# A change to a kernel

A Trainium2 kernel in raw Bass. Each change is traced through the code before it is run; then its result is given, and at the end why.

## The inputs

From the reference program:

~~~python
kernel_name = 'mk_adaln_d2_jaxref_r4_15f364'
~~~

The reference program's inputs, by name, type and shape:

~~~text
L0_attn_x: float32 [2, 1024, 512]
L0_attn_Wk: float32 [64, 512]
L0_attn_Wv: float32 [64, 512]
L0_attn_Wq: float32 [64, 512]
L0_attn_Wa_w: float32 [64, 512]
L0_attn_Wa_b: float32 [64]
L0_attn_lam: float32 [64]
L0_attn_norm_w: float32 [64]
L0_attn_Wo: float32 [512, 64]
L0_ffn_w_gate_up: float32 [4096, 512]
L0_ffn_w_proj: float32 [512, 2048]
L0_c: float32 [2, 512]
L0_wmod: float32 [512, 3072]
L1_attn_time_decay: float32 [512]
L1_attn_time_first: float32 [512]
L1_attn_time_mix_key: float32 [1, 1, 512]
L1_attn_time_mix_value: float32 [1, 1, 512]
L1_attn_time_mix_receptance: float32 [1, 1, 512]
L1_attn_Wk: float32 [512, 512]
L1_attn_Wv: float32 [512, 512]
L1_attn_Wr: float32 [512, 512]
L1_attn_Wo: float32 [512, 512]
L1_ffn_wq_gate: int32 [1408, 512]
L1_ffn_s_gate: float32 [1408]
L1_ffn_wq_up: int32 [1408, 512]
L1_ffn_s_up: float32 [1408]
L1_ffn_wq_down: int32 [512, 1408]
L1_ffn_s_down: float32 [512]
L1_c: float32 [2, 512]
L1_wmod: float32 [512, 3072]
~~~

## The kernel

This version passes the check below. Parts that the changes do not touch are left out, as marked.

~~~python
from contextlib import ExitStack
import math
import concourse.bass as bass
from concourse import mybir
F32 = mybir.dt.float32
BF16 = mybir.dt.bfloat16
F16 = mybir.dt.float16
I32 = mybir.dt.int32
ALU = mybir.AluOpType
ACT = mybir.ActivationFunctionType
AX = mybir.AxisListType
P = 128
B, S, D = 2, 1024, 512
KD = D // P
NS = 64
TG = 512
NJ = TG // P
NG = B * S // TG
GB = S // TG
NT = B * S // P
NC = S // P
H0 = 2048
H1 = 1408
# ... lines 24 to 33 stand in the diff
CODES = KD * 2 * H1 + M1 * D
CODE_PARTS = 32
ORDER = (0, 2, 1, 3)
SHARED = KD * (TG + 1) + 3 * KD * TG + KD * TG + 4 * KD * P + 8 * TG
PAIRS, DOWN_PAIRS = KD * H0 // D, M0 // 2
# ... lines 39 to 42 left out
WSTEPS = 7
# ... lines 44 to 46 left out
class Count:
# ... lines 48 to 54 left out
    def link(self, ins):
        self.did(ins)
        self.settle()
def at_chunk(scan, name, t):
    return scan[name][t % NC // HC][:, t // NC * HC + t % HC]
def at_group(scan, name, g):
    return scan[name][g % GB][:, g // GB * HC:(g // GB + 1) * HC]
def finish_section(nc, dve, c, keep, n, src, done, mark):
    a, j = SECTIONS[n]
    if j in KIND:
        kind = KIND[j]
        one, scale = (1.0 if kind in (1, 3) else 0.0), (HS if kind >= 2 else 1.0)
        dst = keep["modv"][:, a * 4 + kind].rearrange("p f b -> p (f b)")
        nc.vector.tensor_scalar(dst, src, one, scale, ALU.add, ALU.mult).then_inc(done, 1)
# ... lines 69 to 78 left out
    c.link(nc.vector.tensor_scalar(sgn, val, 0.0, 2.0, ALU.is_ge, ALU.mult))
    c.link(nc.vector.scalar_tensor_tensor(dst, sgn, -1.0, val, ALU.add, ALU.mult))
    c.link(nc.vector.tensor_scalar(dst, dst, 0.25, 0.5 if (a, j) == (1, 2) else 1.0, ALU.max, ALU.mult))
    ins = nc.vector.scalar_tensor_tensor(dst, sgn, -1.0, dst, ALU.add, ALU.mult)
    if (a, j) == (1, 5):
        c.link(ins)
        ins = nc.vector.tensor_tensor(dst, dst, keep["sdown"][:].unsqueeze(2).broadcast_to([P, KD, B]), ALU.mult)
    return ins
def head(nc, dram, keep, scan, sems, whole, ctx):
    def sb(name, shape, dt=F32):
        return ctx.enter_context(nc.sbuf_tensor(name, shape, dt))
    def pb(name, shape, dt=F32):
        return ctx.enter_context(nc.psum_tensor(name, shape, dt))
    def sem(name):
# ... lines 93 to 99 stand in the diff
    scan["LT"][0] = sb("LT", [P, NT // 2, 3, P])[:]
    MS = 3
# ... lines 102 to 124 left out
    state, kept, base, res, w, dw = ([scan[n][:, b] for b in range(B)] for n in ("state", "kept", "base", "res", "w", "dw"))
    err, sur = ([scan[n][:, b:b + 1] for b in range(B)] for n in ("err", "sur"))
    junk = [scan["junk"][:, b] for b in range(B)]
    okt, okp, okrow = lam[:, 0:B * HC], lam[:, NT:NT + 4], lam[0:1, NT + 4:NT + 8]
# ... lines 129 to 138 left out
    py = [pcum[:, 2 * NJ * NS - (B - b) * NS:2 * NJ * NS - (B - b - 1) * NS] for b in range(B)]
# ... lines 140 to 146 left out
    consts, act_steps, c_silu, lam_sig, dve_steps = (
        sem(n) for n in ("consts", "act_steps", "c_silu", "lam_sig", "dve_steps"))
# ... lines 149 to 160 left out
    (resid, res_out, squared, gated, w_ready, y_full, y_out, h_full, h_out, kept_ready, dw_ready, checked) = (
        [sem(f"{n}{b}") for b in range(B)] for n in (
            "resid", "res_out", "squared", "gated", "w_ready", "y_full", "y_out", "h_full", "h_out", "kept_ready",
            "dw_ready", "checked"))
# ... lines 165 to 172 stand in the diff
    def share(h, ops):
        h, n = h - TERNARY_FROM, HALVES - TERNARY_FROM
        return range(max(0, ops * h // n), max(0, min(ops, ops * (h + 1) // n)))
    def ternary_step(n):
        if n == 0:
            return 0, 0
        q, i = divmod(n - 1, WSTEPS)
        if q == PAIRS - 1:
            return q, i + 1
# ... lines 182 to 188 stand in the diff
    def _(sp):
        def load_x(u):
# ... lines 191 to 283 left out
    def _(act):
        def cast(q, i):
# ... lines 286 to 289 left out
            if i < 2:
                kind, dst, scale = ((ACT.Abs, wabs, 2.0), (ACT.Sign, wsgn, 1.0))[i]
                nc.scalar.activation(dst[:, q % 2], wraw[:, q % 2], kind, scale=scale).then_inc(w_cast, 1)
# ... lines 293 to 303 left out
        def squares(u):
# ... lines 305 to 307 left out
            nc.scalar.activation(sq[u % 2][:].rearrange("p j k d -> p j (k d)"), pp[:, :, 0:2 * NS],
                                 ACT.Square).then_inc(sq_ready, 1)
        def gate_tanh(u):
            act.wait_ge(z_ready, u + 1)
            nc.scalar.activation(z[u % 2], z[u % 2], ACT.Tanh, scale=0.5).then_inc(tanh_z, 1)
# ... lines 313 to 338 left out
        nc.scalar.activation(ctmp[:], cT[:], ACT.Tanh, scale=0.5).then_inc(act_steps, 1)
        act.wait_ge(params_in, 16 * 9)
        nc.scalar.activation(lam[:], lam[:], ACT.Exp, scale=-1.0).then_inc(act_steps, 1)
# ... lines 342 to 345 left out
        nc.scalar.activation(junk[0][:, 0, 0:1], ones[:, 0:1], ACT.Exp)
        def inputs(h):
            for u, i in stages(h):
                if 10 <= i < 10 + KD:
                    modulated(u, i - 10)
                elif i == 18:
                    squares(u)
                    gate_tanh(u)
                elif i == 20:
                    alphas(u)
                elif i == 21:
                    exponentials(u, 0)
                    exponentials(u, 1)
                elif i == 25:
                    keep_bt(u)
                if i in (25, 27, 29, 31):
                    transposed(u, (i - 25) // 2)
# ... lines 363 to 365 left out
        def kept_state(n, b):
# ... lines 367 to 369 left out
            nc.scalar.activation(kept[b], state[b][:, n % 2], ACT.Copy, scale=g1[:, b * NC + n:b * NC + n + 1]
                                 ).then_inc(kept_ready[b], 1)
        def surprise(n, r, b):
            src = base[b] if r == 0 else res[b]
            act.wait_ge(res_out[b], n * R + r + 1)
            nc.scalar.activation(junk[b][:, 0], src[:, 1], ACT.Square, accum_out=err[b]).then_inc(squared[b], 1)
            act.wait_ge(squared[b], n * R + r + 1)
            nc.scalar.activation(sur[b], err[b], ACT.Tanh, scale=0.5 / SURPRISE).then_inc(gated[b], 1)
# ... lines 378 to 386 stand in the diff
        def keep_y(n, b):
            for other in range(B):
                act.wait_ge(y_full[other], n + 1)
            nc.scalar.activation(keep["y"][:, b * NC + n], py[b], ACT.Copy).then_inc(y_out[b], 1)
        for h in range(FROM, 0):
            inputs(h)
            casts(h)
        act.wait_ge(ready, 2)
        for n in range(HC):
            for r in range(R):
                for b in range(B):
                    h = 2 * (n * R + r) + b
                    surprise(n, r, b)
                    if (r, b) == (1, 0) and n:
                        keep_y(n - 1, 0)
                        keep_y(n - 1, 1)
# ... lines 403 to 415 stand in the diff
    def _(pe):
        def section(n, part):
            a, j = SECTIONS[n]
            if part == 0:
                pe.wait_ge(wmod_in[n % MS], 16 * (n // MS + 1))
            for f in (2 * part, 2 * part + 1):
                for k in range(KD):
                    mm = nc.tensor.matmul(pcol[n][:, f * B:(f + 1) * B], wmod[:, n % MS, k, f * P:(f + 1) * P],
                                          csilu[:, a, k, :], start=(k == 0), stop=(k == KD - 1))
            if part:
                mm.then_inc(mod_ps, 1)
        def section_row(n):
            a, j = SECTIONS[n]
            pe.wait_ge(wmod_in[n % MS], 16 * (n // MS + 1))
            if n == 2:
                pe.wait_ge(kq_ready, 8)
            else:
                pe.wait_ge(mod_out, n)
            for k in range(KD):
                mm = nc.tensor.matmul(prow, csilu[:, a, k, :], wmod[:, n % MS, k, :], start=(k == 0), stop=(k == KD - 1))
            mm.then_inc(mod_row, 1)
        def section_columns(n):
            pe.wait_ge(mod_kept, n - 1)
            for f in range(KD):
                mm = nc.tensor.transpose(pcol[n][:, f * B:(f + 1) * B], wmod[0:B, n % MS, 0, f * P:(f + 1) * P], ident[0:B, 0:B])
            mm.then_inc(mod_ps, 1)
# ... lines 442 to 517 left out
        def inputs(h):
            for u, i in stages(h):
                if 10 <= i < 10 + KD:
                    feature_major(u, i - 10)
                elif 14 <= i < 14 + NJ:
                    projection(u, i - 14)
                elif i == 20:
                    cumulated(u, 0)
                    cumulated(u, 1)
                elif i in (25, 27, 29, 31):
                    transposes(u, (i - 25) // 2)
                elif i in (26, 28, 30, 32):
                    products(u, (i - 26) // 2)
# ... lines 531 to 535 left out
        def residual(n, r, b):
# ... lines 537 to 540 left out
            else:
                if r == 1:
                    pe.wait_ge(l_out, ORDER.index(t // NJ) * NJ + n % NJ + 1)
                pe.wait_ge(w_ready[b], n * R + r)
            if n or r:
                pe.wait_ge(res_out[b], n * R + r)
# ... lines 547 to 553 left out
        def states(n, b):
            pe.wait_ge(w_ready[b], n * R + R)
            if n % NJ == 0:
                pe.wait_ge(bt_kept, ORDER.index((b * NC + n) // NJ) + 1)
            if n:
                pe.wait_ge(h_out[b], n + 1)
            nc.tensor.matmul(ph[b], at_chunk(scan, "bt", b * NC + n), w[b][:, (n * R + REFINE) % 2], start=True, stop=True).then_inc(h_full[b], 1)
        def outputs(n, b):
            t = b * NC + n
# ... lines 563 to 567 left out
            nc.tensor.matmul(py[b], at_chunk(scan, "LT", t)[:, 2], w[b][:, (n * R + REFINE) % 2], start=True, stop=False)
            nc.tensor.matmul(py[b], at_chunk(scan, "kqT", t)[:, 2], state[b][:, n % 2], start=False, stop=True).then_inc(y_full[b], 1)
        for h in range(FROM, 0):
            means(h)
            inputs(h)
        pe.wait_ge(ready, 2)
        for n in range(HC):
            for r in range(R):
                for b in range(B):
                    h = 2 * (n * R + r) + b
                    residual(n, r, b)
                    means(h)
                    inputs(h)
                    if late_section(h)[1] == 0:
                        section_row(late_section(h)[0])
                    if late_section(h)[1] == 2:
                        section_columns(late_section(h)[0])
# ... lines 585 to 587 left out
                        else:
                            outputs(n - 1, 0)
                            outputs(n - 1, 1)
# ... lines 591 to 596 stand in the diff
        nc.tensor.transpose(pm[0][0:1, 0:P], okp[:, 3:4], ident[:]).then_inc(ok_t, 1)
    @block.vector
    def _(dve):
# ... lines 600 to 611 left out
        def norm_rows(u, j):
            if j == 0:
# ... lines 614 to 616 left out
                c.link(nc.vector.scalar_tensor_tensor(nmr[:], mv[:, :, 0], -1.0, rstd[:, u % 2], ALU.mult, ALU.mult))
# ... lines 618 to 646 left out
        def before(u):
            dve.wait_ge(cum_ready, u + 1)
            nc.vector.tensor_tensor(lprev[u % 2], pc, la[u % 2], ALU.subtract).then_inc(lp_ready, 1)
# ... lines 650 to 658 left out
        def tilted(u, i):
# ... lines 660 to 663 left out
            if i < 2:
                ins = nc.vector.tensor_tensor(kt[u % 2][:, :, i], chunk(scan["kq"], u)[:, :, i], upin[u % 2], ALU.mult)
            elif i == 2:
                if u >= 2:
                    dve.wait_ge(kt_full, (u - 1) * NJ)
                ins = nc.vector.tensor_tensor(qy[u % 2][:], chunk(scan["kq"], u)[:, :, 1], up[u % 2], ALU.mult)
            else:
# ... lines 671 to 673 left out
                ins = nc.vector.tensor_tensor(bt[u % 2][:], chunk(scan["kq"], u)[:, :, 0], be[u % 2], ALU.mult)
# ... lines 675 to 683 left out
        def section(n):
            dve.wait_ge(mod_ps, max(n + 1, 2))
            ins = finish_section(nc, dve, c, keep, n, pcol[n], mod_out, n + 1)
            if ins:
                ins.then_inc(row_out, 1)
        def ternary(q, i):
            if (q, i) != (0, 0):
                dve.wait_ge(w_steps, number[q, i] - 1)
            wt, scale = keep["wt"][:, 2 * q:2 * q + 2], wscale[:, q % 2]
            if i < 2:
                dve.wait_ge(mean_full, 2 * q + i + 1)
                ins = nc.vector.tensor_scalar(scale[:, i], pm[0], 1e-8, None, ALU.max, ALU.max,
                                              accum_out=wsmax[:, 2 * q + i:2 * q + i + 1])
            elif i == 2:
                ins = nc.vector.tensor_tensor(whash[:], scale, wabs[:, q % 2], ALU.is_lt)
            elif i == 3:
                dve.wait_ge(w_cast, 3 * q + 2)
                ins = nc.vector.tensor_tensor(whash[:], whash[:], wsgn[:, q % 2], ALU.mult)
            elif i == 4:
                ins = nc.vector.tensor_tensor(whash[:], whash[:], scale, ALU.mult)
            elif i == 5:
                dve.wait_ge(w_cast, 3 * q + 3)
                ins = nc.vector.tensor_tensor(whash[:], whash[:], wt, ALU.subtract)
            else:
                ins = nc.vector.tensor_tensor(wt, wt, whash[:], ALU.add)
# ... lines 709 to 728 left out
        nc.vector.tensor_scalar(cum[:], cum[:], half[:, 0:1], None, ALU.subtract).then_inc(ready, 1)
# ... lines 730 to 748 left out
        def inputs(h):
            for u, i in stages(h):
                if u and 0 <= i < NJ:
                    norm_stats(u, i)
                elif u and i == 4:
                    norm_sums(u)
                elif u and 6 <= i < 6 + NJ:
                    norm_rows(u, i - 6)
                elif i == 18:
                    gate_in(u)
                    values(u)
                elif i == 19:
                    lengths(u)
                    log_alphas(u)
                elif i == 20:
                    keys(u, 0)
                    keys(u, 1)
                elif i == 21:
                    before(u)
                    betas(u, 0)
                elif i == 22:
                    betas(u, 1)
                    if u:
                        growths(u).then_inc(ready, 1)
                    else:
                        c.did(growths(u))
                elif i in (23, 24):
                    tilted(u, 2 * (i - 23))
                    tilted(u, 2 * (i - 23) + 1)
                elif i == 25:
                    spans(u, 0)
                    spans(u, 1)
                elif i in (26, 28, 30, 32):
                    masked(u, (i - 26) // 2)
        def residual(n, r, b):
            t = b * NC + n
            dve.wait_ge(resid[b], n * R + r + 1)
            if r == 0:
                nc.vector.tensor_tensor(base[b], scan["v"][:, t:t + 1].broadcast_to([P, 2, NS]), pr[b], ALU.subtract
                                        ).then_inc(res_out[b], 1)
            else:
                nc.vector.tensor_tensor(res[b], base[b], pr[b], ALU.subtract).then_inc(res_out[b], 1)
        def weighted(n, r, b):
            src = base[b] if r == 0 else res[b]
# ... lines 793 to 802 stand in the diff
            t = b * NC + n
            dve.wait_ge(h_full[b], n + 1)
            dve.wait_ge(kept_ready[b], n + 1)
            if n:
                dve.wait_ge(y_full[b], n)
            if n >= NJ - 1:
# ... lines 809 to 818 stand in the diff
                ternary(*ternary_step(i))
        for h in range(FROM, 0):
            inputs(h)
            late(h)
        for n in range(HC):
# ... lines 824 to 835 stand in the diff
                for at in (h, h + 1):
# ... lines 837 to 858 stand in the diff
        c.link(nc.vector.tensor_reduce(okrow[:, 0:1], pm[0][0:1, 0:P], AX.X, ALU.min))
        c.link(nc.vector.tensor_copy(keep["settled"][:], okrow[:, 0:1]))
GENERAL = ("started", "rows_ready", "cols_full", "cols_ready", "beta_ready", "h_ready", "read_full", "e_ready", "err_full",
           "gate_ready", "w_ready", "diag_ready", "spread_full", "decay_ready", "y_full", "y_out", "back_full", "back_out")
def general_scan(nc, keep, scan, mem, banks, signals, ctx):
# ... lines 864 to 870 left out
    beta, h, first, e = part(NS, P), part(NS, P), part(NS, NT), part(NS, 2)
# ... lines 872 to 874 left out
    (started, rows_ready, cols_full, cols_ready, beta_ready, h_ready, read_full, e_ready, err_full, gate_ready, w_ready,
# ... lines 876 to 879 left out
    def _(dve):
        with dve.If(dve.value_load(keep["settled"][:]) == 0):
            nc.vector.memset(h[:], 0.0).then_inc(started, 1)
            for n in range(NT):
                nc.vector.memset(first[:, n:n + 1], 0.0 if n % NC == 0 else 1.0).then_inc(started, 1)
            dve.wait_ge(started, at[started] + NT + 1)
            with dve.Fori(0, NT) as n:
# ... lines 887 to 893 left out
                nc.vector.tensor_scalar(h[:], h[:], first[:, bass.ds(n, 1)], None, ALU.mult).then_inc(h_ready, 1)
                dve.wait_ge(beta_ready, at[beta_ready] + n * 2 + 1)
                nc.vector.tensor_tensor(beta[:], beta[:], cols[:, 0], ALU.mult).then_inc(beta_ready, 1)
                with dve.Fori(0, P) as t:
# ... lines 898 to 907 left out
                    nc.vector.scalar_tensor_tensor(w[:], gate[:], 1.0, e[:, 0:1], ALU.add, ALU.mult).then_inc(w_ready, 1)
                    dve.wait_ge(w_ready, at[w_ready] + s + 1)
# ... lines 910 to 920 left out
            dve.wait_ge(back_out, at[back_out] + NT)
    @block.scalar
    def _(act):
        with act.If(act.value_load(keep["settled"][:]) == 0):
            with act.Fori(0, NT) as n:
                with act.Fori(0, P) as t:
                    act.wait_ge(err_full, at[err_full] + n * P + t + 1)
                    nc.scalar.activation(gate[:], p_err[0:NS, 0:1], ACT.Tanh, scale=0.5 / SURPRISE).then_inc(gate_ready, 1)
# ... lines 929 to 954 left out
def groups(nc, dram, keep, scan, shared, sems, ctx):
    def sb(name, shape, dt=F32):
        return ctx.enter_context(nc.sbuf_tensor(name, shape, dt))
# ... lines 958 to 961 left out
    ident, ones, modv, gates, bmax = keep["ident"], keep["ones"], keep["modv"], keep["gates"], keep["bmax"]
    wdecay, first, mix = keep["wdecay"], keep["first"], keep["mix"]
# ... lines 964 to 969 left out
    ynT = hf[0:NS, 1]
    stats, mv, taken = sb("g_stats", [P, NJ, 6]), sb("g_mv", [P, NJ, 2]), sb("g_taken", [P, 1])
# ... lines 972 to 978 stand in the diff
        v = shared[:, taken_shared[0]:taken_shared[0] + n]
        taken_shared[0] += n
# ... lines 981 to 989 left out
    last, state = sb("last", [P, B, KD, 1]), sb("wkv_state", [P, B, 3, KD])
    omix, ndecay, nfirst = sb("omix", [P, 3, KD]), sb("ndecay", [P, KD]), sb("nfirst", [P, KD])
    wmod = [xs[2 + i] for i in range(2)]
    CUT = CODES // CODE_PARTS
    flat = xs[3][:].rearrange("p j d -> p (j d)")
    codes = flat[:, 0:2 * CUT].bitcast(I32).rearrange("p (s n) -> p s n", s=2)
# ... lines 996 to 1002 stand in the diff
    wdown1 = wproj.bitcast(F16)
    pg = [pb(f"g_g{i}", [P, TG]) for i in range(2)]
# ... lines 1005 to 1026 left out
    kept_ready, squared, gated_ready, w_ready, dw_ready, checked = (
        sems[f"{n}0"] for n in ("kept_ready", "squared", "gated", "w_ready", "dw_ready", "checked"))
    ROUNDS, CHUNKS, CASTS, TERNARY = HC * R, HC, 3 * PAIRS, WSTEPS * PAIRS
    WMOD_AT, WRAW_AT = (2 * 16, 2 * 16), (PAIRS // 2 * 16, PAIRS // 2 * 16)
    MT = (M0, M1)
# ... lines 1032 to 1043 stand in the diff
    STEPS = HC * (R + 1)
    SECTION, SECTION_PERIOD = 3, 6
    SETTLED_AT = 41
    def scan_step(q):
        n, odd = (q + PREFIX - 1, 0) if q < 0 else divmod(q - 1, 2)
        n += 0 if q < 0 else PREFIX - 1
        return (HC + n // (R + 1), n % (R + 1)) if 0 <= n < STEPS and not odd else None
    def round_no(n, r):
        return (n - HC) * R + r
    def section_part(q):
        n, stage = divmod(q - SECTION, SECTION_PERIOD)
        return n + EARLY_SECTIONS, stage
# ... lines 1056 to 1058 left out
    def code_parts(t):
        t -= CODES_FROM
        return range(CODE_PARTS * t // CODES_TILES, min(CODE_PARTS, CODE_PARTS * (t + 1) // CODES_TILES)) if t >= 0 else ()
# ... lines 1062 to 1087 left out
    def tensor_program(pe, tiles):
# ... lines 1089 to 1117 left out
        def scan_unit(n, r):
            w = scan["w"]
            if r < R:
                dst, full = take("res", n, r)
                if r:
                    pe.wait_ge(w_ready, ROUNDS + round_no(n, r))
# ... lines 1124 to 1137 left out
            pe.wait_ge(w_ready, ROUNDS + round_no(n, R))
# ... lines 1139 to 1154 left out
        def section(n):
            (a, j), i = SECTIONS[n], n - EARLY_SECTIONS
            dst, full = take("row", n)
            pe.wait_ge(wmod_in[i % 2], WMOD_AT[i % 2] + 16 * (i // 2 + 1))
            for k in range(KD):
                mm = nc.tensor.matmul(dst[0:B, :], keep["csilu"][:, a, k, :], wmod[i % 2][:, k, :],
                                      start=(k == 0), stop=(k == KD - 1))
            mm.then_inc(full, 1)
        def section_columns(n):
            dst, full = take("section", n)
            wait_freed(pe, "row", n)
            for f in range(KD):
                mm = nc.tensor.transpose(dst[:, f * B:(f + 1) * B], wmod[(n - EARLY_SECTIONS) % 2][0:B, 0, f * P:(f + 1) * P],
                                         ident[0:B, 0:B])
            mm.then_inc(full, 1)
# ... lines 1170 to 1216 left out
        def side(q):
            if scan_step(q):
                scan_unit(*scan_step(q))
            n, stage = section_part(q)
# ... lines 1221 to 1295 left out
    def vector_program(dve, tiles):
# ... lines 1297 to 1352 left out
        def gated(f, j):
# ... lines 1354 to 1359 left out
            if layer:
                ins = nc.vector.tensor_tensor(tmp[:, j % 2], pd[j][:], row, ALU.mult)
            else:
                root = wait_root(("sums", f))
                ins = nc.vector.scalar_tensor_tensor(tmp[:, j % 2], pd[j][:], root[:, j:j + 1], row, ALU.mult, ALU.mult)
# ... lines 1365 to 1372 left out
        def scan_evac(n, r):
            wait_full(dve, "res", n, r)
            src = bank("res", n, r)[:, 0:2 * B * NS].rearrange("p (b k d) -> p b k d", b=B, k=2)
            if r == 0:
                ins = nc.vector.tensor_tensor(scan["base"], scan_v[:, :, n:n + 1].broadcast_to([P, B, 2, NS]), src, ALU.subtract)
            else:
                ins = nc.vector.tensor_tensor(scan["res"], scan["base"], src, ALU.subtract)
            ins.then_inc(freed("res", n, r), 1)
        def weighted(n, r):
# ... lines 1382 to 1401 stand in the diff
                wait_full(dve, "y", n - 1)
            for b in range(B):
                t = b * NC + n
                ins = nc.vector.scalar_tensor_tensor(scan["state"][:, b, 1 - n % 2], bank("h", n)[0:NS, b * NS:(b + 1) * NS],
                                                     gh[:, t:t + 1], scan["kept"][:, b], ALU.mult, ALU.add)
            ins.then_inc(freed("h", n), 1)
        def scan_first(q):
            if scan_step(q):
                n, r = scan_step(q)
                if r < R:
# ... lines 1412 to 1424 stand in the diff
                nc.vector.tensor_tensor(okp[:, 3:4], okp[:, 0:1], okp[:, 2:3], ALU.mult).then_inc(ok_ready, 1)
            else:
# ... lines 1427 to 1429 left out
                c.link(nc.vector.tensor_copy(keep["settled"][:], okrow[:, 0:1]))
        def section(n):
            if n in GATE_ROWS and GATE_ROWS.index(n) >= 2:
                dve.wait_ge(row_kept, 16 * B * (GATE_ROWS.index(n) - 1))
            wait_full(dve, "section", n)
            ins = finish_section(nc, dve, c, keep, n, bank("section", n)[:, 0:KD * B], freed("section", n), use["section", n] // 2 + 1)
            if ins:
                ins.then_inc(row_out, 1)
        def ternary(p, i):
# ... lines 1439 to 1446 left out
            if i == 2:
                for half in range(2):
                    wait_freed(dve, "mean", p, half)
                ins = nc.vector.tensor_tensor(whash, wscale, wabs, ALU.is_lt)
            elif i == 3:
                dve.wait_ge(w_cast, CASTS + 3 * p + 2)
                ins = nc.vector.tensor_tensor(whash, whash, wsgn, ALU.mult)
            elif i == 4:
                ins = nc.vector.tensor_tensor(whash, whash, wscale, ALU.mult)
            elif i == 5:
                dve.wait_ge(w_cast, CASTS + 3 * p + 3)
                ins = nc.vector.tensor_tensor(whash, whash, wt, ALU.subtract)
            else:
                ins = nc.vector.tensor_tensor(wt, wt, whash, ALU.add)
# ... lines 1461 to 1482 left out
        def code_bound():
            c.settle()
            nc.vector.tensor_reduce(bmax[:, 5:6], wmax1[:], AX.X, ALU.max).then_inc(w1_max, 1)
# ... lines 1486 to 1517 left out
        def edge(i):
# ... lines 1519 to 1522 left out
            if ORDER[i] % GB:
                nc.vector.tensor_copy(hm[:, :, 0:1], last[:, b]).then_inc(edge_ready, 1)
# ... lines 1525 to 1536 left out
        def maxima(i, m):
# ... lines 1538 to 1545 left out
            nc.vector.tensor_tensor(kd[:], kd[:], run[:, 0, 0:TG], ALU.subtract).then_inc(d_ready, 1)
# ... lines 1547 to 1597 left out
        def side(q):
# ... lines 1599 to 1606 left out
            n, stage = section_part(q)
# ... lines 1608 to 1693 left out
    def scalar_program(act, tiles):
        def y_columns(i):
            wait_full(act, "yT", i)
            nc.scalar.activation(ynT, bank("yT", i)[0:NS, :], ACT.Copy, scale=keep["normw"][:]).then_inc(freed("yT", i), 1)
        def modulated(f, k):
# ... lines 1699 to 1706 left out
            nc.scalar.activation(h16[f % 2][:, 0, k], bank(key, k)[:], ACT.Identity, scale=sc, bias=bi).then_inc(h_ready, 1)
            nc.scalar.activation(hf[:, k % 2], bank(key, k)[:], ACT.Identity, scale=sc, bias=bi).then_inc(freed(key, k), 1)
        def modulated1(i, k):
# ... lines 1710 to 1713 left out
            nc.scalar.activation(hm[:, k, 1:TG + 1], bank(key, k)[:], ACT.Identity, scale=modv[:, 5, k, b:b + 1],
                                 bias=modv[:, 4, k, b:b + 1]).then_inc(freed(key, k), 1)
        def earlier(i, w, k):
# ... lines 1717 to 1722 left out
            nc.scalar.activation(xmix[:, w, k], hm[:, k, 0:TG], ACT.Copy, scale=omix[:, w, k:k + 1]).then_inc(pre_ready, 1)
# ... lines 1724 to 1729 left out
        def surprise(n, r):
            src, s = scan["res" if r else "base"], ROUNDS + round_no(n, r)
            wait_freed(act, "res", n, r)
            for b in range(B):
                ins = nc.scalar.activation(scan["junk"][:, b, 0], src[:, b, 1], ACT.Square, accum_out=err[:, b:b + 1])
            ins.then_inc(squared, 1)
            act.wait_ge(squared, s + 1)
            nc.scalar.activation(sur, err, ACT.Tanh, scale=0.5 / SURPRISE).then_inc(gated_ready, 1)
        def kept_state(n):
            if n > HC:
                wait_freed(act, "h", n - 1)
            for b in range(B):
# ... lines 1742 to 1749 stand in the diff
                ins = nc.scalar.activation(scan["junk"][:, b, 2], scan["w"][:, b, round_no(n, REFINE) % 2], ACT.Square,
                                           accum_out=size[:, t:t + 1])
            ins.then_inc(checked, 1)
# ... lines 1753 to 1755 left out
        def scan_part(q):
            if scan_step(q):
                n, r = scan_step(q)
                if r < R:
# ... lines 1760 to 1766 stand in the diff
            nc.scalar.activation(wmod[(n - EARLY_SECTIONS) % 2][0:B, 0], bank("row", n)[0:B, :], ACT.Copy
                                 ).then_inc(freed("row", n), 1)
        def cast(p, i):
# ... lines 1770 to 1773 left out
            dst, kind, scale = ((wabs, ACT.Abs, 2.0), (wsgn, ACT.Sign, 1.0),
                                (keep["wt"][:, 2 * (PAIRS + p):2 * (PAIRS + p) + 2], ACT.Copy, 1.0))[i]
            nc.scalar.activation(dst, wraw[:, p % 2], kind, scale=scale).then_inc(w_cast, 1)
# ... lines 1777 to 1780 left out
        def gate_tanh(t):
            layer, _, m, _ = place(t)
            act.wait_ge(gate_full, t + 1)
            scale = keep["sgate1"][:, m:m + 1] if layer else 0.5 / HS
            nc.scalar.activation(th[:], pg[0][:], ACT.Tanh, scale=scale).then_inc(th_ready, 1)
        def high_part(t):
# ... lines 1787 to 1791 left out
            if layer == 0:
# ... lines 1793 to 1796 left out
                nc.scalar.activation(sqh[:, m % 2], hid[:, t % 2], ACT.Square).then_inc(sq_ready, 1)
        def evacuated(i, m, w):
# ... lines 1799 to 1803 left out
            else:
                nc.scalar.activation(rt[:], bank(*key)[:], ACT.Tanh, scale=0.5).then_inc(freed(*key), 1)
        def slacks(i, m):
# ... lines 1807 to 1809 left out
            nc.scalar.activation(eb[:], kd[:], ACT.Relu, scale=-1.0, bias=wdecay[:, m:m + 1]).then_inc(relu_ready, 1)
            nc.scalar.activation(ea[:], kd[:], ACT.Relu, bias=ndecay[:, m:m + 1]).then_inc(relu_ready, 1)
            nc.scalar.activation(fa[:], kd[:], ACT.Relu, bias=first[:, m:m + 1]).then_inc(relu_ready, 1)
            nc.scalar.activation(fb[:], kd[:], ACT.Relu, scale=-1.0, bias=nfirst[:, m:m + 1]).then_inc(relu_ready, 1)
        def exponentials(i, m):
            act.wait_ge(relu_ready, (i * KD + m + 1) * 4)
            nc.scalar.activation(eb[:], eb[:], ACT.Exp, scale=-1.0)
            nc.scalar.activation(ea[:], ea[:], ACT.Exp, scale=-1.0).then_inc(e_out, 1)
            nc.scalar.activation(fa[:], fa[:], ACT.Exp, scale=-1.0)
            nc.scalar.activation(fb[:], fb[:], ACT.Exp, scale=-1.0).then_inc(f_out, 1)
# ... lines 1820 to 1827 left out
        def side(q):
            scan_part(q)
            n, stage = section_part(q)
# ... lines 1831 to 1922 left out
    def sync_program(sp, tiles):
# ... lines 1924 to 1960 left out
        def load_wmod(n):
            (a, j), i = SECTIONS[n], n - EARLY_SECTIONS
            if i >= 2:
                wait_full(sp, "section", n - 2)
# ... lines 1965 to 1974 left out
        def side(q):
# ... lines 1976 to 1978 left out
            n, stage = section_part(q)
# ... lines 1980 to 1997 left out
        for t in tiles:
# ... lines 1999 to 2006 left out
            if t == CODES_FROM + CODES_TILES:
                sp.wait_ge(steps, code_no[CODE_PARTS - 1])
                for i in range(2):
                    sp.wait_ge(codes_kept[i], 16 * CODE_PARTS // 2)
                load_x(3)
            o = t - M0 * (NG - 1)
            if o == 0:
                for s in range(2):
                    sp.wait_ge(codes_kept[s], 16 * CODE_PARTS // 2)
# ... lines 2016 to 2060 left out
_INS = ["x", "w4", "lam", "wab", "normw", "wo0", "wt", "c0", "wmod0", "decay", "first", "mix", "w1", "wo1",
        "codes", "sgate", "sup", "sdown", "c1", "wmod1"]
def build(nc, dram):
    with ExitStack() as whole:
        def sb(name, shape, dt=F32):
            return whole.enter_context(nc.sbuf_tensor(name, shape, dt))
        keep = {
# ... lines 2068 to 2070 left out
            "first": sb("first", [P, KD]), "mix": sb("mix", [P, 3, KD]), "modv": sb("modv", [P, 8, KD, B]),
            "sdown": sb("sdown", [P, KD]), "gcol": sb("gcol", [P, 4, KD * B]), "okay": sb("okay", [P, NT + 8]),
            "gates": sb("gates", [P, 4, B, D]), "y": sb("y", [P, NT, NS]), "settled": sb("settled", [1, 1], I32),
# ... lines 2074 to 2088 left out
        HT = NT // 2
        scan = {"kq": part(P, (NT, 2, NS)), "al": part(P, (NT, NS)), "v": part(P, (NT, NS)),
                "state": part(NS, (B, 2, NS)), "kept": part(NS, (B, NS)), "base": part(P, (B, 2, NS)),
                "res": part(P, (B, 2, NS)), "w": part(P, (B, 2, NS)), "dw": part(P, (B, NS)),
# ... lines 2093 to 2099 stand in the diff
        keep["wraw"], keep["wabs"], keep["wsgn"] = part(P, (2, 2, D)), part(P, (2, D), BF16), part(P, (2, D), BF16)
        keep["wscale"], keep["whash"] = part(P, (2, D), BF16), part(P, (2, D), BF16)
        dram["rows"] = nc.dram_tensor("gate_rows", (len(GATE_ROWS), B, D), F32).ap()
# ... lines 2103 to 2113 left out
def kernel(**inputs):
# ... lines 2115 to 2118 left out
    a = {n: _np.asarray(v) for n, v in inputs.items()}
# ... lines 2120 to 2128 left out
    arrays = {
# ... lines 2130 to 2134 left out
        "decay": columns(a["L1_attn_time_decay"]), "first": columns(a["L1_attn_time_first"]),
# ... lines 2136 to 2152 left out
~~~

## The check

Each version is built for the chip and then run in the instruction-level simulator with its race detector on. The run must end, and the outputs must be finite and agree with the reference within bounds. A version can fail by a data race, a semaphore race, a deadlock, NaN or inf, wrong values, a read of memory that it has not written, or a refusal by the build. The simulator fills memory that was never written with NaN and refuses most reads of bytes that still belong to an earlier tile.

## Change 1, to the kernel above

~~~diff
--- before.py
+++ after.py
@@ -24,10 +24,10 @@
 M0, M1 = H0 // P, H1 // P
 GROUP = 64
 MID = P // 2 - 1
-REFINE = 4
+REFINE = 3
 R = REFINE + 1
 HC = NC // 2
-SETTLED = 4e-12
+SETTLED, NEAR, RATE = 4e-12, 1.44e-9, 0.0025
 SPAN = 2.3e17
 HS = 16.0
 TOP, TINY = 2.0 ** 14, 1e-18
@@ -93,7 +93,7 @@
         sems[name] = whole.enter_context(nc.semaphore(name))
         return sems[name]
     ident, ones, groupmean, modv, bmax = keep["ident"], keep["ones"], keep["groupmean"], keep["modv"], keep["bmax"]
-    span, g1, gh, change, size = (scan[n] for n in ("span", "g1", "gh", "change", "size"))
+    span, g1, gh, change, prior, size = (scan[n] for n in ("span", "g1", "gh", "change", "before", "size"))
     cum, half, mask = sb("cum", [P, P]), sb("half", [P, 2]), sb("mask", [P, 3, P])
     bab, loga4, w4 = sb("bab", [P, NS]), sb("loga4", [P, NS]), sb("w4", [P, KD, 4 * NS])
     eh = sb("eh", [NS, NT, 2])
@@ -165,8 +165,9 @@
     ok_ready, ok_t = sem("ok_ready"), sem("ok_t")
     C_TANH, LAM_EXP, DECAY_EXP, LAM_LN = 1, 2, 3, 4
     HALVES = 2 * HC * R
-    BEGIN = (-26, -18, 6, 16)
-    FROM, TERNARY_FROM = -28, -18
+    BEGIN = (-26, -19, 5, 12)
+    FROM, TERNARY_FROM = -29, -18
+    TAIL = range(HALVES, BEGIN[3] + 24)
     STEPS = WSTEPS * PAIRS
     def stages(h):
         return [(u, h - BEGIN[u] + 10) for u in range(NG)]
@@ -182,7 +183,7 @@
         return (q + 1, 0) if i == 3 else (q, i + 1 if i < 3 else i)
     number = {ternary_step(n): n + 1 for n in range(STEPS)}
     def late_section(h):
-        n, stage = divmod(h - BEGIN[3] - 11, 4)
+        n, stage = divmod(h - BEGIN[3] - 10, 4)
         return (n + 2, stage) if 0 <= n < EARLY_SECTIONS - 2 else (None, None)
     block = ctx.enter_context(nc.Block())
     @block.sync
@@ -378,9 +379,13 @@
         def section_row(n):
             act.wait_ge(mod_row, n - 1)
             nc.scalar.activation(wmod[0:B, n % MS, 0], prow, ACT.Copy).then_inc(mod_kept, 1)
+        def nearing(n, b):
+            act.wait_ge(dw_ready[b], 2 * n + 1)
+            nc.scalar.activation(junk[b][:, 1], dw[b], ACT.Square, scale=RATE ** 0.5,
+                                 accum_out=prior[:, b * NC + n:b * NC + n + 1]).then_inc(checked[b], 1)
         def settled(n, b):
             t = b * NC + n
-            act.wait_ge(dw_ready[b], n + 1)
+            act.wait_ge(dw_ready[b], 2 * n + 2)
             nc.scalar.activation(junk[b][:, 1], dw[b], ACT.Square, accum_out=change[:, t:t + 1])
             nc.scalar.activation(junk[b][:, 2], w[b][:, (n * R + REFINE) % 2], ACT.Square, accum_out=size[:, t:t + 1]
                                  ).then_inc(checked[b], 1)
@@ -403,13 +408,19 @@
                     inputs(h)
                     if r == 0 and n:
                         settled(n - 1, b)
-                    if r == 3:
+                    if r == R - 2:
                         kept_state(n, b)
+                    if r == R - 1:
+                        nearing(n, b)
                     if late_section(h)[1] == 0:
                         section_row(late_section(h)[0])
                     casts(h)
         for b in range(B):
             settled(HC - 1, b)
+        for h in TAIL:
+            inputs(h)
+            if late_section(h)[1] == 0:
+                section_row(late_section(h)[0])
         for b in range(B):
             keep_y(HC - 1, b)
     @block.tensor
@@ -591,6 +602,12 @@
                 if r == R - 1:
                     states(n, 0)
         states(HC - 1, 1)
+        for h in TAIL:
+            inputs(h)
+            if late_section(h)[1] == 0:
+                section_row(late_section(h)[0])
+            if late_section(h)[1] == 2:
+                section_columns(late_section(h)[0])
         for b in range(B):
             outputs(HC - 1, b)
         pe.wait_ge(ok_ready, 1)
@@ -793,10 +810,12 @@
             dve.wait_ge(gated[b], n * R + r + 1)
             dve.wait_ge(res_out[b], n * R + r + 1)
             if r == 0 and n:
-                dve.wait_ge(dw_ready[b], n)
+                dve.wait_ge(dw_ready[b], 2 * n)
             if r == 1 and n:
                 dve.wait_ge(y_full[b], n)
-                dve.wait_ge(checked[b], n)
+                dve.wait_ge(checked[b], 2 * n)
+            if r == R - 1:
+                dve.wait_ge(dw_ready[b], 2 * n + 1)
             nc.vector.scalar_tensor_tensor(w[b][:, (n * R + r) % 2], src[:, 0], sur[b], src[:, 0], ALU.mult, ALU.add
                                            ).then_inc(w_ready[b], 1)
         def states(n, b):
@@ -809,10 +828,10 @@
                 dve.wait_ge(ready, 3 + b)
             nc.vector.scalar_tensor_tensor(state[b][:, 1 - n % 2], ph[b], gh[:, t:t + 1], kept[b], ALU.mult, ALU.add
                                            ).then_inc(h_out[b], 1)
-        def changes(n, b):
-            dve.wait_ge(w_ready[b], n * R + R)
-            if n:
-                dve.wait_ge(checked[b], n)
+        def changes(n, b, last):
+            dve.wait_ge(w_ready[b], n * R + R - 1 + last)
+            if n or last:
+                dve.wait_ge(checked[b], 2 * n + last)
             nc.vector.tensor_tensor(dw[b], w[b][:, 0], w[b][:, 1], ALU.subtract).then_inc(dw_ready[b], 1)
         def late(h):
             for i in share(h, STEPS):
@@ -824,12 +843,16 @@
             for r in range(R):
                 h = 2 * (n * R + r)
                 residual(n, r, 0)
+                if r == R - 1:
+                    changes(n, 0, 0)
                 inputs(h)
                 late(h)
                 if r == 0 and n:
-                    changes(n - 1, 1)
+                    changes(n - 1, 1, 1)
                     states(n - 1, 1)
                 residual(n, r, 1)
+                if r == R - 1:
+                    changes(n, 1, 0)
                 weighted(n, r, 0)
                 inputs(h + 1)
                 late(h + 1)
@@ -837,22 +860,28 @@
                     if late_section(at)[1] == 3:
                         section(late_section(at)[0])
                 if r == R - 1:
-                    changes(n, 0)
+                    changes(n, 0, 1)
                     states(n, 0)
                 weighted(n, r, 1)
-        changes(HC - 1, 1)
+        changes(HC - 1, 1, 1)
         states(HC - 1, 1)
+        for h in TAIL:
+            inputs(h)
+            if late_section(h)[1] == 3:
+                section(late_section(h)[0])
         dve.wait_ge(w_steps, WSTEPS * PAIRS)
         c.did(nc.vector.tensor_reduce(bmax[:, 2:3], wsmax[:], AX.X, ALU.max))
         c.did(nc.vector.tensor_reduce(okp[:, 1:2], span[:], AX.X, ALU.max))
         c.settle()
         c.did(nc.vector.tensor_scalar(okp[:, 2:3], okp[:, 1:2], SPAN, None, ALU.is_le))
         for b in range(B):
-            dve.wait_ge(checked[b], HC)
+            dve.wait_ge(checked[b], 2 * HC)
         c.settle()
-        halves = [a[:].rearrange("p (b n) -> p b n", b=B)[:, :, 0:HC] for a in (size, change)]
-        c.link(nc.vector.scalar_tensor_tensor(okt.rearrange("p (b n) -> p b n", b=B), halves[0], SETTLED, halves[1],
-                                              ALU.mult, ALU.is_ge))
+        whole_size, last, first = (a.rearrange("p (b n) -> p b n", b=B)[:, :, 0:HC] for a in (size[:], change[:], prior[:, 0:NT]))
+        limit = okt.rearrange("p (b n) -> p b n", b=B)
+        c.link(nc.vector.scalar_tensor_tensor(limit, whole_size, SETTLED, first, ALU.mult, ALU.max))
+        c.link(nc.vector.scalar_tensor_tensor(limit, whole_size, NEAR, limit, ALU.mult, ALU.min))
+        c.link(nc.vector.tensor_tensor(limit, limit, last, ALU.is_ge))
         c.link(nc.vector.tensor_reduce(okp[:, 0:1], okt, AX.X, ALU.min))
         nc.vector.tensor_tensor(okp[:, 3:4], okp[:, 0:1], okp[:, 2:3], ALU.mult).then_inc(ok_ready, 1)
         dve.wait_ge(ok_t, 1)
@@ -972,7 +1001,7 @@
     ROOTS = 4 * NG + NG
     var, rstd, power = sb("g_var", [P, ROOTS, NJ]), sb("g_rstd", [P, ROOTS, NJ]), sb("g_power", [P, NJ])
     nmr, ysum = sb("g_nmr", [P, NJ]), sb("g_ysum", [P, NJ])
-    bnd, fac, wmax1 = sb("bnd", [P, 8]), sb("fac", [P, 8]), sb("wmax1", [P, CODE_PARTS])
+    bnd, fac, wmax1 = sb("bnd", [P, 8]), sb("fac", [P, 8]), scan["before"]
     taken_shared = [0]
     def part(*shape):
         n = math.prod(shape)
@@ -996,7 +1025,7 @@
     codes16 = flat[:, 2 * CUT:3 * CUT].bitcast(F16).rearrange("p (s n) -> p s n", s=2)
     wraw, wabs, wsgn, wscale, whash = (keep[n] for n in ("wraw", "wabs", "wsgn", "wscale", "whash"))
     okt, okp, okrow = keep["okay"][:, 0:NT], keep["okay"][:, NT:NT + 4], keep["okay"][0:1, NT + 4:NT + 8]
-    g1, gh, change, size, err, sur = (scan[n] for n in ("g1", "gh", "change", "size", "err", "sur"))
+    g1, gh, change, prior, size, err, sur = (scan[n] for n in ("g1", "gh", "change", "before", "size", "err", "sur"))
     scan_v = scan["v"].rearrange("p (b n) d -> p b n d", b=B)
     wgu, wproj = keep["wgu"], keep["wproj"]
     wgu1 = wgu.bitcast(F16)
@@ -1032,12 +1061,12 @@
     TILES = NG * (M0 + M1)
     ADDS = M0 - 2
     PREP = (None, 26, 74, 122, 179, 201, 245, 278)
-    ATT = [54 + 56 * i for i in range(NG)]
+    ATT = [54 + 54 * i for i in range(NG)]
     SUMS = [3 * M0 * (i + 1) + 1 for i in range(NG)]
     SPLIT = M0 + 1
     CODES_FROM, CODES_TILES = SPLIT, 22
     BOUND = 3 * (CODES_FROM + CODES_TILES) + 3
-    PERIOD, FIRST = 9, 11
+    PERIOD, FIRST = 8, 11
     MIXES = (((0, 0),), ((0, 1),), ((0, 2), (1, 0)), ((0, 3), (1, 1), (2, 0)), ((1, 2), (1, 3), (2, 1)), ((2, 2), (2, 3)))
     mix_no = {m: n for n, m in enumerate(sum(MIXES, ()))}
     PREFIX = 7
@@ -1382,20 +1411,24 @@
             src, s = scan["res" if r else "base"], round_no(n, r)
             dve.wait_ge(gated_ready, ROUNDS + s + 1)
             if r == 0 and n > HC:
-                dve.wait_ge(dw_ready, n)
+                dve.wait_ge(dw_ready, 2 * n)
             if r == 1 and n > HC:
                 wait_full(dve, "h", n - 1)
                 wait_full(dve, "y", n - 1)
-                dve.wait_ge(checked, n)
+                dve.wait_ge(checked, 2 * n)
+            if r == R - 1:
+                dve.wait_ge(dw_ready, 2 * n + 1)
             for b in range(B):
                 ins = nc.vector.scalar_tensor_tensor(scan["w"][:, b, s % 2], src[:, b, 0], sur[:, b:b + 1], src[:, b, 0],
                                                      ALU.mult, ALU.add)
             ins.then_inc(w_ready, 1)
+        def changes(n, last):
+            dve.wait_ge(w_ready, ROUNDS + round_no(n, R - 1 + last))
+            if n > HC or last:
+                dve.wait_ge(checked, 2 * n + last)
+            nc.vector.tensor_tensor(scan["dw"], scan["w"][:, :, 0], scan["w"][:, :, 1], ALU.subtract).then_inc(dw_ready, 1)
         def states(n):
-            dve.wait_ge(w_ready, ROUNDS + round_no(n, R))
-            if n > HC:
-                dve.wait_ge(checked, n)
-            nc.vector.tensor_tensor(scan["dw"], scan["w"][:, :, 0], scan["w"][:, :, 1], ALU.subtract).then_inc(dw_ready, 1)
+            changes(n, 1)
             wait_full(dve, "h", n)
             dve.wait_ge(kept_ready, n + 1)
             if n > HC:
@@ -1412,13 +1445,17 @@
                     scan_evac(n, r)
                 else:
                     states(n)
+                if r == R - 1:
+                    changes(n, 0)
         def scan_second(q):
             if scan_step(q) and scan_step(q)[1] < R:
                 weighted(*scan_step(q))
         def settled(stage):
             if stage == 0:
-                dve.wait_ge(checked, NC)
-                c.link(nc.vector.scalar_tensor_tensor(okt, size[:], SETTLED, change[:], ALU.mult, ALU.is_ge))
+                dve.wait_ge(checked, 2 * NC)
+                c.link(nc.vector.scalar_tensor_tensor(okt, size[:], SETTLED, prior[:, 0:NT], ALU.mult, ALU.max))
+                c.link(nc.vector.scalar_tensor_tensor(okt, size[:], NEAR, okt, ALU.mult, ALU.min))
+                c.link(nc.vector.tensor_tensor(okt, okt, change[:], ALU.is_ge))
                 c.link(nc.vector.tensor_reduce(okp[:, 0:1], okt, AX.X, ALU.min))
                 c.link(nc.vector.tensor_reduce(okp[:, 1:2], scan["span"][:], AX.X, ALU.max))
                 c.link(nc.vector.tensor_scalar(okp[:, 2:3], okp[:, 1:2], SPAN, None, ALU.is_le))
@@ -1742,8 +1779,15 @@
                 ins = nc.scalar.activation(scan["kept"][:, b], scan["state"][:, b, n % 2], ACT.Copy,
                                            scale=g1[:, b * NC + n:b * NC + n + 1])
             ins.then_inc(kept_ready, 1)
+        def nearing(n):
+            act.wait_ge(dw_ready, 2 * n + 1)
+            for b in range(B):
+                t = b * NC + n
+                ins = nc.scalar.activation(scan["junk"][:, b, 1], scan["dw"][:, b], ACT.Square, scale=RATE ** 0.5,
+                                           accum_out=prior[:, t:t + 1])
+            ins.then_inc(checked, 1)
         def outputs(n):
-            act.wait_ge(dw_ready, n + 1)
+            act.wait_ge(dw_ready, 2 * n + 2)
             for b in range(B):
                 t = b * NC + n
                 nc.scalar.activation(scan["junk"][:, b, 1], scan["dw"][:, b], ACT.Square, accum_out=change[:, t:t + 1])
@@ -1760,7 +1804,9 @@
                     surprise(n, r)
                 else:
                     outputs(n)
-                if r == 3:
+                if r == R - 1:
+                    nearing(n)
+                if r == R - 2:
                     kept_state(n)
         def section_row(n):
             wait_full(act, "row", n)
@@ -2093,7 +2139,7 @@
                 "junk": part(P, (B, 3, NS), BF16),
                 "LT": [None, part(P, (HT, 3, P))], "kqT": [None, part(NS, (HT, 3, P))], "bt": [None, part(P, (HT, NS))],
                 "err": sb("err", [P, B])[:], "sur": sb("sur", [P, B])[:], "span": sb("span", [P, 2 * NG]),
-                "g1": sb("g1", [NS, NT]), "gh": sb("gh", [NS, NT]), "change": sb("change", [P, NT]), "size": sb("size", [P, NT])}
+                "g1": sb("g1", [NS, NT]), "gh": sb("gh", [NS, NT]), "change": sb("change", [P, NT]), "before": sb("before", [P, CODE_PARTS]), "size": sb("size", [P, NT])}
         later = taken[0]
         scan["kqT"][0], scan["bt"][0] = part(NS, (HT, 3, P)), part(P, (HT, NS))
         taken[0] = later
~~~

### Trace

1. Hunks in order.
- Constants: `REFINE` 4→3, so `R`=4; `NEAR` and `RATE` are new.
- Head setup: `prior` names `scan["before"]`. `BEGIN` becomes (-26,-19,5,12), `FROM` -29, and `TAIL = range(HALVES, BEGIN[3] + 24)` is new. `late_section` uses offset 10.
- Scalar head: `nearing` is added, `settled` waits on `2 * n + 2`, and there is a tail loop.
- Tensor head: a tail loop before the last `outputs`.
- Vector head: waits on `dw_ready`/`checked` are doubled, `changes` takes `last`, there is a tail loop, and the settled formula changes.
- Groups: `wmax1` becomes `scan["before"]`. `ATT` spacing goes to 54 and `PERIOD` to 8. The same doubling is made for vector and scalar, with `nearing`.
- Build: `before` is allocated as [P, 32] fp32.

2. Do the stages all run? `NC`=8, `HC`=4, `HALVES`=2·4·4=32, `TAIL`=32..35. Stage i = h-BEGIN[u]+10. For u=1, i=0 falls at h=-29, which is `FROM`. For u=3, i=32 falls at h=34, inside the tail. u=0 has i=22 at h=-14 and i=32 at h=-4. u=1 has growths (i=22) at h=-7, before `wait_ge(ready, 2)`, and `masked(1,3)` at h=3. Chunk 3 of b=1 is first read in round 1 at h≥26, under the `l_out` wait. Nothing is dropped.

3. Parity of w. Round r writes slot (4n+r)%2, and the final round is slot 1. `weighted(n,0)` writes slot 0, last used by `changes(n-1,b,1)`; `dw_ready >= 2n` closes it. `weighted(n,1)` writes slot 1, still read by `outputs(n-1)` and by scalar `settled(n-1)`; `y_full >= n` and `checked >= 2n` close it. `weighted(n,3)` overwrites slot 1, which the early `changes` reads as w1; `if r == R - 1: dve.wait_ge(dw_ready[b], 2 * n + 1)` closes it.

4. The dw buffer in the head, n=0, b=0. `changes(0,0,0)` waits `w_ready >= 3` and writes dw (`dw_ready` 1). `nearing` waits 1, reads dw and sets `checked` 1. `changes(0,0,1)` waits `w_ready >= 4` and `checked >= 1`, and sets `dw_ready` 2. `settled(0,0)` waits 2 and sets `checked` 2. For n=3: `changes` waits `checked` 6, `nearing` waits 7, the last `changes` waits `checked` 7, `settled` waits 8, final `checked` 8 = 2·HC. Both semaphores count exactly, with one incrementing engine each.

5. Can those waits form a cycle? At r=3 the vector queue runs residual b0, `changes(n,0,0)`, inputs, residual b1, `changes(n,1,0)`, weighted b0, inputs, `changes(n,0,1)`. The scalar queue runs surprise b0, inputs(h), `nearing(n,0)`, surprise b1, inputs(h+1), `nearing(n,1)`. Weighted b0 needs the surprise, which is ahead of `nearing`. The wait `checked[0] >= 2n+1` comes after vector inputs(h+1), and scalar reaches `nearing(n,0)` without needing anything later. For b1 the last `changes` is in the next round's r=0, after `nearing(n,1)` in scalar order. No cycle.

6. `junk[b][:, 1]` is written by both `nearing` and `settled`. From `nearing(n)` to `settled(n)` the chain is `checked` 2n+1 → `dw_ready` 2n+2. From `settled(n-1)` to `nearing(n)` it is `checked` 2n → `dw_ready` 2n+1. The unsignalled first activation in `settled` sits in front of a signalled one on ScalarE, whose queue the Trainium skill's PSUM material calls strict FIFO.

7. Late sections: n = (h-22)//4. Row 2 runs at h=22. PE waits `kq_ready` 8, and `keys(3,1)` is stage 20, h=12-10+20=22. Does the same half block? Vector inputs(22) come right after residual b0, whose matmul PE issued before its inputs, so the count arrives. Columns at 24 wait for `mod_kept` 1, from scalar at 22. Section at 25. Row 3 at 26 waits `mod_out` 3, set in pair 24. If three late sections exist, the last is row 30, in the main loops, then column 32 and section 33, covered by the tensor and vector tail loops. The value of `EARLY_SECTIONS` is left out; the old loop ended at h=39, which allowed three at most.

8. Tail order. Scalar settles with `dw_ready` 8, set by `changes(HC-1, b, 1)` before the vector tail. PE `states(HC-1,1)` precedes its tail; vector `states(3,1)` needs `ready` 4, given by `growths(3)` at h=24. `keep_y(3)` is after the tail, as is PE `outputs(3)`. No cycle.

9. PSUM of `pcum`: `py` occupies its last columns. `cumulated(2)` is at h=15 and `cumulated(3)` at h=22; their stage-21 readers finish at h=16 and 23. Chunk turns are at h=16 and 24, so `outputs(1)` and `outputs(2)` fall near those readers. The waits of `outputs` and `cumulated` are in left-out lines. The old alignment (16, 26 against 20, 30) passed, so some ordering must be in those lines; whether it fits offset 7 between u=2 and u=3 cannot be shown here.

10. Group counts. `ROUNDS`=16 equals the b0 head total. n=4: `changes(4,0)` waits `w_ready` 16+3, and b0's `dw_ready` goes 8→9. `nearing` waits 9 and sets `checked` 9. `states` → `changes(4,1)` waits `w_ready` 20 and `checked` 9, giving `dw_ready` 10. `outputs` waits 2·4+2=10. n=7 ends at `checked` 16 = 2·NC. `weighted(4,3)` waits 9, and `changes(n,0)` in `scan_first` precedes `scan_second`. Scalar does the surprise before `nearing`. All match.

11. `scan_step`: `STEPS`=20. Negative q gives units 0..5, so the prefix now includes (5,0). From q=1, unit 6 is (5,1); unit 19 is at q=27. `SETTLED_AT`=41 is later. Unit (5,0) follows `states(4)` in each queue. `kept_state` at r=2 waits for h of the previous chunk before overwriting kept.

12. Aliasing of `before`: `prior[:, 0:NT]` is 16 of 32 columns, all written by `nearing` (b·8+n) before `checked` 16. `wmax1` is filled from tile `CODES_FROM`=17, q≈51, after the q=41 read; `code_bound` reads all 32 later. If that writer is on vector, the linked read is settled first. Columns 16..31 are never read as prior.

13. New operands: the Square scale is the immediate 0.05 with an fp32 accumulator, `NEAR`/`SETTLED` are immediates, and in-place fp32 is in SBUF. All are legal. The head's shapes are [P, 2, 4] for all four. The extra 128 bytes replace `g_wmax1` in groups; the head total cannot be formed.

14. Values: acceptance needs change² ≤ 1.44e-9·size and either ≤ 4e-12·size or a twenty-fold contraction. The remaining error is then about 2e-6 relative; otherwise `settled`=0 selects the general scan. Accuracy holds in both.

15. `ATT` = 54,108,162,216, above `SUMS` 49,97,145,193. `FIRST`+4·8=43 is below 54. The per-slot users are left out, so a wait placed ahead of its producer is possible there but not shown.

16. Weighing: every printed count closes. The riskiest new access is the early dw/w read, closed by `dve.wait_ge(dw_ready[b], 2 * n + 1)` and by `checked` 2n+last. What remains is schedule shifts in unseen lines, where a deadlock or a bank race would be the fault. The forecast is a pass.

Verdict before the run: it passes the check (chance of passing: 70 in 100).

### Result

The version passed the check. It also gave the right result on a Trainium2 chip.

## Why change 1 passed

A near version failed with a data race:

~~~text
RaceCondition: Single-core race (core 0)
READ(gates) without proper synchronization with prior op WRITE(gates) that updates x_in1 to 16, but this READ only waited on x_in1 >= 0. The prior op is SDMA packets on HWDGE queue of SP (qSPDynamicHW) engines 0,1,2,3,4,5,6,7,8,9,10,11,12,13,14,15 (#6 on engine 0).
Prior Instruction I-58 :  SP DMACopy out=[dt.float32@gates_set+2048:[[4096, 128], [512, 4], [1, 512]]] in=[dt.float32@in_x_set+524288:[[512, 128], [65536, 4], [1, 512]]] queue=qSPDynamicHW mode=Copy oob_is_err=True cce_op=AluOpType.bypass single_packet=False ant_dge_precooked=True  update:S[x_in1]+=16
[cut]
~~~

From that version to this one:

~~~diff
--- before.py
+++ after.py
@@ -167,5 +167,5 @@
     HALVES = 2 * HC * R
     BEGIN = (-26, -19, 5, 12)
-    FROM, TERNARY_FROM = -28, -18
+    FROM, TERNARY_FROM = -29, -18
     TAIL = range(HALVES, BEGIN[3] + 24)
     STEPS = WSTEPS * PAIRS
~~~

The easiest place to break is the first half step of the head. Stage number is `h - BEGIN[u] + 10`. With `BEGIN[1]` = -19, stage 0 of u=1 falls at h = -29, and the vector program runs `norm_stats(u, i)` there. Every printed pre-loop is `for h in range(FROM, 0)`, so only a `FROM` of -29 or less reaches it.

The near version kept -28, the one line that differs. It starts u=1 at stage 1 and never runs `norm_stats(1, 0)`. The message names I-58, an SP load into `gates` from `in_x` at element 524288. That is 1024·512, the start of batch 1, which is group 2 = `ORDER[1]`, the input of u=1. A read of `gates` waited only on `x_in1 >= 0`. The message does not name the reader. Likely it is `norm_stats(1, 1)`, with the wait for the load standing in the dropped j=0 call, whose body is left out.

The rule comes from the code and the message: the loop must start no later than the least stage-0 h among u=1, 2 and 3. For u=2 and u=3 stage 0 is at -5 and 2. At h = -29, u=0 is at stage 7, where the `if u and` guards do nothing.

The trace in hindsight. The forecast was right. Step 2 decided it: `i=0` of u=1 at -29, equal to `FROM`, is the place where the near version broke.

Step 7 is false in "Vector inputs(22) come right after residual b0": h=22 is n=2, r=3, so `changes(2, 0, 0)` stands between, waiting for `w_ready` 11 and `checked` 4, both met earlier.
Step 13 is false in "replaces `g_wmax1`": the buffer was `wmax1`.

Step 9 guessed that "some ordering must be in those lines"; step 15 and the late-section count in step 7 also rest on left-out lines. The pass settles the doubts of steps 9 and 15 for this schedule, in the simulator; the chip run showed a right result.

To carry over. When start offsets of a software pipeline move, recompute the step of every unit's first stage that does work in the loop and compare the earliest with the loop's first step: a dropped first stage can take a load's only wait with it.
